# A change to a kernel

A Trainium2 kernel in Tile. Each change is traced through the code before it is run; then its result is given, and at the end why.

## The inputs

From the reference program:

~~~python
kernel_name = 'mk_perceiver_d2_seqx_r2_9d626f'
~~~

The reference program's inputs, by name, type and shape:

~~~text
x: float32 [8, 64, 512]
ctx_1024: float32 [8, 1601, 512]
mask_BxS2_bk0: bool [8, 1601]
L0_xattn_wq: float32 [512, 512]
L0_xattn_bq: float32 [512]
L0_xattn_wk: float32 [512, 512]
L0_xattn_bk: float32 [512]
L0_xattn_wv: float32 [512, 512]
L0_xattn_bv: float32 [512]
L0_xattn_wo: float32 [512, 512]
L0_xattn_bo: float32 [512]
L0_attn_Wq: float32 [16, 32, 32]
L0_attn_Wp: float32 [512, 512]
L0_attn_bp: float32 [512]
L0_ffn_gate_w: float32 [64, 512]
L0_ffn_gate_bias: float32 [64]
L0_ffn_Wg: float32 [64, 352, 512]
L0_ffn_Wu: float32 [64, 352, 512]
L0_ffn_Wd: float32 [64, 512, 352]
L0_ffn_Sg: float32 [704, 512]
L0_ffn_Su: float32 [704, 512]
L0_ffn_Sd: float32 [512, 704]
L1_xattn_Wq: float32 [512, 512]
L1_xattn_bq: float32 [512]
L1_xattn_Wkv: float32 [512, 1024]
L1_xattn_bkv: float32 [1024]
L1_xattn_Wo: float32 [512, 512]
L1_xattn_bo: float32 [512]
L1_attn_Wq: float32 [512, 512]
L1_attn_Wk: float32 [512, 512]
L1_attn_Wv: float32 [512, 512]
L1_attn_Wo: float32 [512, 512]
L1_attn_bo: float32 [512]
L1_ffn_rhs: float32 [512, 512]
~~~

## The kernel

This version passes the check below. Parts that the changes do not touch are left out, as marked.

~~~python
import math
from contextlib import ExitStack
import concourse.bass as bass
import concourse.tile as tile
from concourse import bass_isa, mybir
from concourse.masks import make_identity
from concourse._compat import with_exitstack
F32 = mybir.dt.float32
F32R = mybir.dt.float32r
BF16 = mybir.dt.bfloat16
F16 = mybir.dt.float16
I32 = mybir.dt.int32
U8 = mybir.dt.uint8
AF = mybir.ActivationFunctionType
ALU = mybir.AluOpType
AX = mybir.AxisListType
P = 128
B, S, D = 8, 64, 512
S2 = 1601
KEYS = 1608
H, HD = 16, 32
NT = B * S // P
NC = D // P
E, I = 64, 352
I_CHUNKS = ((0, 128), (128, 128), (256, 96))
NG, GS, TOPK_GROUP, TOPK = 8, 8, 4, 8
MAX_DOUBLES = B * S * TOPK // (P + 1)
MAX_SINGLES = E
UNITS = MAX_DOUBLES + MAX_SINGLES
TILES = 2 * MAX_DOUBLES + MAX_SINGLES
DOUBLES = (12, 14, 18, MAX_DOUBLES)
SINGLES = (40, 48, MAX_SINGLES)
ROUTED_SCALE = 2.5
NEG = -1.0e30
MAGIC = 12582912.0
LN_EPS = 1e-5
INV_SQRT_HD = 1.0 / math.sqrt(HD)
KEY_CHUNKS = tuple((k, 256) for k in range(0, 1280, 256)) + ((1280, KEYS - 1280),)
KEY_TILES = tuple((k, min(P, KEYS - k)) for k in range(0, KEYS, P))
SCORE_CHUNK = KEYS // 4
CHUNKS = [(b, i) for b in range(B) for i in range(len(KEY_CHUNKS))]
EARLY = 12
FILLED = 50
NKT = len(KEY_TILES)
# ... lines 45 to 75 left out
):
    nc = tc.nc
    def sbuf(name, bufs, side=None):
        return tc.tile_pool(name=name, bufs=bufs, side=side, reuse_waits="tile")
# ... lines 80 to 82 left out
    dram = ctx.enter_context(tc.tile_pool(name="dram", bufs=1, space=bass.MemoryType.DRAM))
    ps = ctx.enter_context(tc.tile_pool(name="ps", bufs=4, space=bass.MemoryType.PSUM))
    ps2 = ctx.enter_context(tc.tile_pool(name="ps2", bufs=2, space=bass.MemoryType.PSUM))
    def bank(name, shape=(P, 512)):
        return ps.tile(list(shape), F32, tag="mm", name=name)
    def two_banks(name):
        return ps2.tile([P, 2, 512], F32, tag="half", name=name)
    turn = [0]
    def evacuate(dst, src):
        turn[0] ^= 1
        if turn[0]:
            nc.vector.tensor_copy(dst, src)
        else:
            nc.scalar.copy(dst, src)
    xs = [const.tile([P, D], F32, tag=f"x{t}", name=f"x{t}") for t in range(NT)]
    biasT = const.tile([P, 4, NC], F32, tag="biasT", name="biasT")
    ident = const.tile([P, P], F32, tag="ident", name="ident")
    make_identity(nc, ident)
    power = const.tile([P, NT], F32, tag="power", name="power")
    nc.gpsimd.memset(power, -0.5)
    causal = const.tile([P, S], F32, tag="causal", name="causal")
    upper = const.tile([P, S], F32, tag="upper", name="upper")
# ... lines 105 to 116 left out
    before = const.tile([P, NG, NG], F32, tag="before", name="before")
# ... lines 118 to 127 left out
    yT = const.tile([P, NC, NT * P], F32, tag="yT", name="yT")
    def attention_pools(stack, layer):
        wp = stack.enter_context(sbuf(f"weights{layer}", 3 if layer == 0 else 4))
        qp = stack.enter_context(sbuf(f"q{layer}", 1))
        q = qp.tile([P, NC, B, 2, S], F32, tag="qbd", name=f"qbd{layer}")
        nc.gpsimd.memset(q.rearrange("p c b h q -> p (c b h q)"), 0.0)
        return wp, q
    o_dram = dram.tile([TILES, P, D], F32, name="o_dram")
    def clear_slots(zeros):
        at = [*range(2 * DOUBLES[0], 2 * MAX_DOUBLES), *range(2 * MAX_DOUBLES + SINGLES[0], TILES)]
        while at:
            n = 1
            while n < min(8, len(at)) and at[n] == at[0] + n:
                n += 1
            nc.sync.dma_start(
                out=o_dram[at[0] : at[0] + n].rearrange("j p d -> p j d"),
                in_=zeros.unsqueeze(1).to_broadcast([P, n, D]),
            )
            del at[:n]
            yield
    def load_w(src, name):
        t = wpool.tile([P, NC, D], F32, tag="w", name=name)
        nc.sync.dma_start(out=t, in_=src.rearrange("(c p) n -> p c n", p=P))
        return t
    def load_row(i, name):
        t = brow.tile([P, D], F32, tag="brow", name=name)
        nc.sync.dma_start(out=t, in_=bias_r[i : i + 1, :].partition_broadcast(P))
        return t
    spare = [iter(())]
    def meanwhile(n):
        for _ in range(n):
            next(spare[0], None)
    def layernorm(name, row_pool=None, both=False):
        mv = small.tile([P, NT, 2], F32, tag="mv", name=f"mv_{name}")
        for t in range(NT):
            st = small.tile([P, nc.vector.BN_STATS_DIM], F32, tag="bnst", name=f"st_{name}{t}")
            nc.vector.bn_stats(st, xs[t])
            nc.vector.bn_aggr(mv[:, t, :], st)
        rstd = small.tile([P, NT], F32, tag="rstd", name=f"rstd_{name}")
        nc.gpsimd.tensor_scalar(rstd, mv[:, :, 1], LN_EPS, None, ALU.add)
        nc.gpsimd.tensor_tensor(rstd, rstd, power, ALU.pow)
        meanwhile(2)
# ... lines 170 to 172 left out
        for t in range(NT):
            y = ypool.tile(
                [P, D], F32, tag="y", name=f"y_{name}{t}", bufs=NT if row_pool else 2
            )
            nc.vector.tensor_scalar(
                y, xs[t], mv[:, t, 0:1], rstd[:, t : t + 1], ALU.subtract, ALU.mult
            )
            rows.append(y)
            if row_pool is None or both:
                pt = bank(f"yTp_{name}{t}", (P, NC, P))
                for c in range(NC):
# ... lines 184 to 186 left out
        stack.close()
        return rows
    def normalise(t, y, name):
        mv = small.tile([P, 2], F32, tag="mv1", name=f"mv_{name}{t}")
        st = small.tile([P, nc.vector.BN_STATS_DIM], F32, tag="bnst", name=f"st_{name}{t}")
        nc.vector.bn_stats(st, xs[t])
        nc.vector.bn_aggr(mv, st)
        rstd = small.tile([P, 1], F32, tag="rstd1", name=f"rstd_{name}{t}")
        nc.gpsimd.tensor_scalar(rstd, mv[:, 1:2], LN_EPS, None, ALU.add)
        nc.gpsimd.tensor_tensor(rstd, rstd, power[:, 0:1], ALU.pow)
        nc.vector.tensor_scalar(y, xs[t], mv[:, 0:1], rstd, ALU.subtract, ALU.mult)
    def put_q(psum, c, bias):
        for i in range(4):
            r = slice(32 * i, 32 * i + 32)
            dst = qbd[r, c, :, i % 2, :]
            src = psum[r, :].rearrange("p (b q) -> p b q", b=B)
            if bias is None:
                evacuate(dst, src)
            elif i % 2:
                nc.vector.tensor_scalar(dst, src, bias[r, c : c + 1], None, ALU.add)
            else:
                nc.scalar.activation(dst, src, AF.Identity, bias=bias[r, c : c + 1], scale=1.0)
    def project_T(w, srcT, c, name):
        p = bank(name)
        for k in range(NC):
            nc.tensor.matmul(
                p,
                lhsT=w[:, k, c * P : (c + 1) * P],
                rhs=srcT[:, k, :],
                start=(k == 0),
                stop=(k == NC - 1),
            )
        return p
    def project(w, srcT, t, name):
        p = bank(name)
        for k in range(NC):
            nc.tensor.matmul(
                p,
                lhsT=srcT[:, k, t * P : (t + 1) * P],
                rhs=w[:, k, :],
                start=(k == 0),
                stop=(k == NC - 1),
            )
        return p
    def add_bias_to_x(row):
        for t in range(NT):
            nc.gpsimd.tensor_tensor(xs[t], xs[t], row, ALU.add)
    k_dram = dram.tile([B, NC, P, KEYS], F32, name="k_dram")
    v_dram = dram.tile([B, KEYS, D], F32, name="v_dram")
    w_int_dram = dram.tile([D, D], BF16, name="w_int_dram")
    w_scale_dram = dram.tile([P, D], F32, name="w_scale_dram")
    def split(dst_hi, dst_lo, src, low_engine):
        nc.scalar.copy(dst_hi, src)
        low_engine.tensor_tensor(dst_lo, src, dst_hi, ALU.subtract)
    def key_value_projector(kv, order):
        w_parts = []
        for i in range(2):
            parts = [kv.tile([P, NC, D], F32R, tag=f"w{i}{h}", name=f"w1kv{i}{h}_{order[0][0]}", bufs=1) for h in "hl"]
            for k in range(NC):
                raw = kv.tile(
# ... lines 247 to 257 left out
        def stage_chunk(b, i):
            k0, n = KEY_CHUNKS[i]
            raw = kv.tile([P, NC, n], F32, tag="ctx", name=f"ctx{b}_{i}", bufs=1)
            nc.sync.dma_start(
                out=raw, in_=ctxT[b, :, k0 : k0 + n].rearrange("(c p) k -> p c k", p=P)
            )
            hi = kv.tile([P, NC, n], F32R, tag="ctxh", name=f"ctxh{b}_{i}")
            lo = kv.tile([P, NC, n], F32R, tag="ctxl", name=f"ctxl{b}_{i}")
            split(hi, lo, raw, nc.gpsimd)
            staged[b, i] = hi, lo
        def project_chunk(b, i):
            k0, n = KEY_CHUNKS[i]
            hi, lo = staged.pop((b, i))
            kst = kv.tile([P, NC, n], F32, tag="kst", name=f"kst{b}_{i}", bufs=1)
            for c in range(NC):
                p = bank(f"k{b}_{i}_{c}")
                cs = slice(c * P, c * P + P)
                for k in range(NC):
                    for m, (w, x_) in enumerate(((wk_hi, hi), (wk_hi, lo), (wk_lo, hi))):
                        nc.tensor.matmul(
                            p[:, 0:n],
                            lhsT=w[:, k, cs],
                            rhs=x_[:, k, :],
                            start=(k == 0 and m == 0),
                            stop=(k == NC - 1 and m == 2),
                        )
                nc.scalar.activation(
                    kst[:, c, :], p[:, 0:n], AF.Identity, bias=biasT[:, BT_BK1, c : c + 1], scale=1.0
                )
                yield
            nc.sync.dma_start(
                out=k_dram[b, :, :, k0 : k0 + n].rearrange("c p k -> p c k"), in_=kst
            )
            nt = (n + P - 1) // P
            vst = kv.tile([P, nt, D], F32, tag="vst", name=f"vst{b}_{i}", bufs=1)
            for j in range(nt):
# ... lines 294 to 296 left out
                for k in range(NC):
                    for m, (x_, w) in enumerate(((hi, wv_hi), (hi, wv_lo), (lo, wv_hi))):
                        nc.tensor.matmul(
                            p[0:rows, :],
                            lhsT=x_[:, k, o : o + rows],
                            rhs=w[:, k, :],
                            start=(k == 0 and m == 0),
                            stop=(k == NC - 1 and m == 2),
                        )
                    if k == 1:
                        yield
                nc.vector.tensor_copy(vst[0:rows, j, :], p[0:rows, :])
                if j < nt - 1:
                    yield
            full = n // P
            nc.sync.dma_start(
# ... lines 313 to 315 left out
            if full < nt:
                nc.sync.dma_start(
                    out=v_dram[b, k0 + full * P : k0 + n, :], in_=vst[0 : n - full * P, full, :]
                )
            yield
        def project_all():
            stage_chunk(*order[0])
            for n, at in enumerate(order):
                for piece, _ in enumerate(project_chunk(*at)):
                    if piece == 1 and n + 1 < len(order):
                        stage_chunk(*order[n + 1])
                    yield
        return project_all()
    def short_weights(pool, q, kT, b0, scale, masked, name, bufs=2):
        sc = two_banks(f"sc_{name}")
        for par in range(2):
            r = slice(64 * par, 64 * par + 64)
            for c in range(NC):
                for b2 in range(2):
                    b = b0 + b2
                    o = c * P + b2 * S
                    nc.tensor.matmul(
                        sc[:, par, o : o + S],
                        lhsT=q[r, c, b, :, :].rearrange("p h q -> p (h q)"),
                        rhs=kT[r, c, b * S : (b + 1) * S],
                        start=True,
                        stop=True,
                    )
        src = sc.rearrange("p a (g k) -> p (a g) k", k=S)
        pr = pool.tile([P, 16, S], F32, tag="pr", name=f"pr_{name}", bufs=bufs)
        if masked:
            nc.vector.tensor_tensor(
                pr, src, causal.unsqueeze(1).to_broadcast([P, 16, S]), ALU.add
            )
            src = pr
        mx = small.tile([P, 16], F32, tag="mx", name=f"mx_{name}")
        nc.vector.tensor_reduce(mx, src, AX.X, ALU.max)
        nc.vector.tensor_tensor(pr, src, mx.unsqueeze(2).to_broadcast([P, 16, S]), ALU.subtract)
        nc.scalar.activation(pr, pr, AF.Exp, scale=scale)
        sm = small.tile([P, 16], F32, tag="sm", name=f"sm_{name}")
        nc.vector.tensor_reduce(sm, pr, AX.X, ALU.add)
        nc.vector.reciprocal(sm, sm)
        nc.vector.tensor_tensor(pr, pr, sm.unsqueeze(2).to_broadcast([P, 16, S]), ALU.mult)
        return pr
    def short_output(pool, pr, v, w_out, t, name, bufs=2):
        prT = pool.tile([P, 2, NC, P], F32, tag="prT", name=f"prT_{name}", bufs=bufs)
        for par in range(2):
            pt = bank(f"prTp_{name}{par}", (P, NC, P))
            for c in range(NC):
                g = 8 * par + 2 * c
                nc.tensor.transpose(
                    pt[:, c, :], pr[:, g : g + 2, :].rearrange("p g k -> p (g k)"), ident
                )
            evacuate(prT[:, par, :, :], pt)
        yield
        po = two_banks(f"po_{name}")
        for b2 in range(2):
            r = slice(64 * b2, 64 * b2 + 64)
            for c in range(NC):
                for i in range(4):
                    par, hh = i // 2, i % 2
                    h0 = c * P + 32 * i
                    nc.tensor.matmul(
                        po[32 * i : 32 * i + 32, b2, c * S : (c + 1) * S],
                        lhsT=v[r, h0 : h0 + 32],
                        rhs=prT[r, par, c, hh * S : (hh + 1) * S],
                        start=True,
                        stop=True,
                    )
        oT = pool.tile([P, NC, P], F32, tag="oT", name=f"oT_{name}", bufs=bufs)
        for b2 in range(2):
            evacuate(
                oT[:, :, b2 * S : (b2 + 1) * S],
                po[:, b2, 0 : NC * S].rearrange("p (c q) -> p c q", c=NC),
            )
        yield
        pp = project(w_out, oT, 0, f"pp_{name}")
        nc.vector.tensor_tensor(xs[t], pp, xs[t], ALU.add)
        yield
    def short_attention(pool, kT, vs, scale, masked, w_out, name):
        def weights_of(t):
            return short_weights(pool, qbd, kT, 2 * t, scale, masked, f"{name}{t}")
        after = weights_of(0)
        meanwhile(2)
        for t in range(NT):
            pr = after
            if t + 1 < NT:
                after = weights_of(t + 1)
                meanwhile(2)
            for _ in short_output(pool, pr, vs[t], w_out, t, f"{name}{t}"):
                meanwhile(1)
            next(clearing, None)
    early_kv = ExitStack()
    kv = early_kv.enter_context(sbuf("kv0", 2, "right"))
    zeros = kv.tile([P, D], F32, tag="zeros", name="zeros", bufs=1)
    nc.gpsimd.memset(zeros, 0.0)
    clearing = clear_slots(zeros)
    with ExitStack() as stack:
        wpool, qbd = attention_pools(stack, 0)
        pool = stack.enter_context(sbuf("att0", 1))
        w_k = wpool.tile([P, NC, D], F32, tag="w", name="w0k")
        cT = pool.tile([P, NC, B * S], F32, tag="cT", name="cT")
# ... lines 418 to 428 left out
        kT = pool.tile([P, NC, B * S], F32, tag="kT", name="kT0")
# ... lines 430 to 439 left out
        for c in range(NC):
            nc.scalar.activation(
                kT[:, c, :], kp[c], AF.Identity, bias=biasT[:, BT_BK0, c : c + 1], scale=1.0
            )
        vs = []
        for t in range(NT):
            p = project(w_v, cT, t, f"v0p{t}")
            v = pool.tile([P, D], F32, tag="v", name=f"v0_{t}", bufs=NT)
# ... lines 448 to 454 left out
        add_bias_to_x(bo)
        short_attention(pool, kT, vs, INV_SQRT_HD, True, w_o, "x0")
        w_q = wpool.tile([P, NC, P], F32, tag="bd", name="a0q", bufs=1)
        nc.gpsimd.memset(w_q.rearrange("p c n -> p (c n)"), 0.0)
# ... lines 459 to 466 left out
        kT = pool.tile([P, NC, B * S], F32, tag="kT", name="kT1")
        for c in range(NC):
            p = bank(f"q1p{c}")
            nc.tensor.matmul(p, lhsT=w_q[:, c, :], rhs=yT[:, c, :], start=True, stop=True)
            nc.scalar.copy(kT[:, c, :], p)
            put_q(p, c, None)
        vs = []
        for t in range(NT):
            p = bank(f"v1p{t}")
            for c in range(NC):
                nc.tensor.matmul(
                    p[:, c * P : (c + 1) * P],
                    lhsT=yT[:, c, t * P : (t + 1) * P],
                    rhs=w_q[:, c, :],
                    start=True,
                    stop=True,
                )
            v = pool.tile([P, D], F32, tag="v", name=f"v1_{t}", bufs=NT)
            evacuate(v, p)
            vs.append(v)
        add_bias_to_x(bo)
        short_attention(pool, kT, vs, math.sqrt(HD), False, w_o, "a0")
    late_kv = ExitStack()
    with ExitStack() as stack:
        found = stack.enter_context(sbuf("found", 1))
        AHEAD = 3
# ... lines 493 to 496 left out
        gate = rt.tile([P, NC, E], F32, tag="gate", name="gate", bufs=1)
        nc.sync.dma_start(out=gate, in_=gate_wT.rearrange("(c p) e -> p c e", p=P))
        gbias = rt.tile([P, E], F32, tag="gbias", name="gbias", bufs=1)
        nc.sync.dma_start(out=gbias, in_=gate_bias.partition_broadcast(P))
        rows = layernorm("n2", rt, True)
        y_dram = dram.tile([NT * P, D], F32, name="y_dram")
        for t in range(NT):
            nc.sync.dma_start(out=y_dram[t * P : (t + 1) * P, :], in_=rows[t])
        iota_r = rt.tile([P, P], F32, tag="iota_r", name="iota_r", bufs=1)
        nc.gpsimd.iota(
            iota_r, [[1, P]], base=0, channel_multiplier=0, allow_small_or_imprecise_dtypes=True
        )
        iota_h = rt.tile([P, P], F16, tag="iota_h", name="iota_h", bufs=1)
        nc.vector.tensor_copy(iota_h, iota_r)
        token = rt.tile([P, NT], F32, tag="token", name="token", bufs=1)
        nc.gpsimd.iota(
            token, [[P, NT]], base=0, channel_multiplier=1, allow_small_or_imprecise_dtypes=True
        )
        ones = rt.tile([P, P], F32, tag="ones", name="ones", bufs=1)
        nc.gpsimd.memset(ones, 1.0)
        earlier = rt.tile([P, P], F32, tag="earlier", name="earlier", bufs=1)
# ... lines 518 to 528 left out
        for t in range(NT):
# ... lines 530 to 538 left out
            scores = rt.tile([P, E], F32, tag="scores", name=f"scores{t}")
            nc.scalar.activation(scores, pl[:, 0:E], AF.Sigmoid)
            choice = rt.tile([P, NG, GS], F32, tag="choice", name=f"choice{t}")
            choice_f = choice.rearrange("p g j -> p (g j)")
            nc.vector.tensor_tensor(choice_f, scores, gbias, ALU.add)
            top = rt.tile([P, NG, 8], F32, tag="top", name=f"top{t}")
            for g in range(NG):
                nc.vector.max(top[:, g, :], choice[:, g, :])
            gsum = rt.tile([P, NG], F32, tag="gsum", name=f"gsum{t}")
# ... lines 548 to 550 left out
            better = rt.tile([P, NG, NG], F32, tag="better", name=f"better{t}")
            equal = rt.tile([P, NG, NG], F32, tag="equal", name=f"equal{t}")
# ... lines 553 to 556 left out
            gmask = rt.tile([P, NG], F32, tag="gmask", name=f"gmask{t}")
            nc.vector.tensor_reduce(gmask, better, AX.X, ALU.add)
            nc.vector.tensor_scalar(gmask, gmask, float(TOPK_GROUP), None, ALU.is_lt)
            nc.vector.tensor_tensor(
                choice, choice, gmask.unsqueeze(2).to_broadcast([P, NG, GS]), ALU.mult
            )
            nc.vector.tensor_scalar(choice_f, choice_f, 0.0, None, ALU.add)
            best = rt.tile([P, 8], F32, tag="best", name=f"best{t}")
            nc.vector.max(best, choice_f)
            rest = rt.tile([P, E], F32, tag="rest", name=f"rest{t}")
# ... lines 567 to 569 left out
            sel = rt.tile([P, E], F32, tag="sel", name=f"sel{t}", bufs=NT)
            nc.vector.tensor_tensor(sel, rest, choice_f, ALU.not_equal)
            rw = rt.tile([P, E], F32, tag="rw", name=f"rw{t}", bufs=NT)
            nc.vector.tensor_tensor(rw, sel, scores, ALU.mult)
            den = rt.tile([P, 1], F32, tag="den", name=f"den{t}")
            nc.vector.tensor_reduce(den, rw, AX.X, ALU.add)
            nc.vector.tensor_scalar(den, den, 1e-20, None, ALU.add)
            nc.vector.reciprocal(den, den)
            nc.vector.tensor_scalar(rw, rw, den, ROUTED_SCALE, ALU.mult, ALU.mult)
# ... lines 579 to 586 left out
        begun = rt.tile([E, NT], F32, tag="begun", name="begun")
        for i in range(NT):
            nc.vector.tensor_scalar(
                begun[:, i : i + 1], pc[0:E, 0:1], float(P * i), None, ALU.is_gt
            )
        n_units = rt.tile([E, 2], F32, tag="n_units", name="n_units")
        nc.vector.tensor_tensor(n_units[:, 0:1], begun[:, 1:2], begun[:, 3:4], ALU.add)
        odd = rt.tile([E, 2], F32, tag="odd", name="odd")
# ... lines 595 to 597 left out
        nc.tensor.matmul(
            pe[0:E, 0:2], lhsT=earlier[0:E, 0:E], rhs=n_units, start=True, stop=False
        )
        nc.tensor.matmul(pe[0:E, 0:2], lhsT=ident[0:E, 0:E], rhs=n_units, start=False, stop=True)
        upto = rt.tile([E, 2], F32, tag="upto", name="upto")
        nc.vector.tensor_copy(upto, pe[0:E, 0:2])
        passed = rt.tile([E, UNITS + 2], F32, tag="passed", name="passed", bufs=1)
        for i, (u0, u1) in enumerate(((0, MAX_DOUBLES), (MAX_DOUBLES, UNITS))):
            nc.vector.tensor_scalar(
                passed[:, u0:u1], iota_r[0:E, 0 : u1 - u0], upto[:, i : i + 1], None, ALU.is_ge
            )
        nc.vector.tensor_copy(passed[:, UNITS:], n_units)
        pm = bank("meta")
        nc.tensor.matmul(
            pm[0:1, 0 : UNITS + 2], lhsT=ones[0:E, 0:1], rhs=passed, start=True, stop=True
        )
        meta = found.tile([1, UNITS + 2], I32, tag="meta", name="meta")
        nc.vector.tensor_scalar(meta[:, 0:UNITS], pm[0:1, 0:UNITS], float(E - 1), None, ALU.min)
        nc.vector.tensor_copy(meta[:, UNITS:], pm[0:1, UNITS : UNITS + 2])
        lead = rt.tile([E, 2, P], F32, tag="lead", name="lead")
        nc.vector.tensor_copy(lead, n_units.unsqueeze(2).to_broadcast([E, 2, P]))
        pb = bank("base")
        for i, (of, m) in enumerate(((0, earlier), (1, earlier), (0, ident))):
            nc.tensor.matmul(
                pb[:, i * E : (i + 1) * E],
                lhsT=lead[:, of, :],
                rhs=m[0:E, 0:E],
                start=True,
                stop=True,
            )
        base = rt.tile([P, 3, E], F32, tag="base", name="base", bufs=1)
        nc.vector.tensor_scalar(base[:, 0], pb[:, 0:E], float(2 * P), 1.0, ALU.mult, ALU.add)
        nc.vector.tensor_scalar(base[:, 1], pb[:, 2 * E : 3 * E], float(2 * P), None, ALU.mult)
        nc.vector.tensor_scalar(
            base[:, 2],
# ... lines 633 to 640 left out
        slot = found.tile([P, NT, TOPK], I32, tag="slot", name="slot")
        share = found.tile([P, NT, TOPK], F32, tag="share", name="share")
        keys = []
        ptab = bank("ptab")
        for t in range(NT):
            pp = bank(f"pos{t}")
            for i in range(t + 1):
                nc.tensor.matmul(
                    pp[:, 0:E],
                    lhsT=earlier if i == t else ones,
                    rhs=chosen[i],
                    start=(i == 0),
                    stop=(i == t),
                )
            key = rt.tile([P, E], F32, tag="key", name=f"key{t}", bufs=NT)
# ... lines 656 to 661 left out
            s8 = rt.tile([P, TOPK], F32, tag="s8", name=f"s8_{t}", bufs=NT)
            nc.vector.max(s8, key)
            keys.append((key, s8))
            nc.vector.tensor_scalar(slot[:, t, :], s8, 1.0, None, ALU.subtract)
            jr = rt.tile([P, 2, TOPK], I32, tag="jr", name=f"jr{t}")
            nc.vector.tensor_scalar(jr[:, 0, :], slot[:, t, :], 7, None, ALU.logical_shift_right)
            nc.vector.tensor_scalar(jr[:, 1, :], slot[:, t, :], P - 1, None, ALU.bitwise_and)
            jrf = rt.tile([P, 2, TOPK], F16, tag="jrf", name=f"jrf{t}")
            nc.vector.tensor_copy(jrf, jr)
            in_row = rt.tile([P, TOPK, P], F16, tag="in_row", name=f"in_row{t}")
# ... lines 672 to 677 left out
            in_tile = rt.tile([P, TOPK, TILES], F16, tag="in_tile", name=f"in_tile{t}")
# ... lines 679 to 693 left out
        table = found.tile([P, TILES], I32, tag="table", name="table")
        nc.vector.tensor_copy(table, ptab[:, 0:TILES])
        for t, (key, s8) in enumerate(keys):
            match = rt.tile([P, TOPK, E], F32, tag="match", name=f"match{t}")
# ... lines 698 to 707 left out
        for _ in clearing:
            pass
        for _ in spare[0]:
# ... lines 711 to 715 left out
        def load_expert(e, name):
            at = bass.ds(e, 1)
            w = fetched.tile([P, 2 * NC * I + 2 * D], F32, tag="we", name=f"we{name}")
            nc.sync.dma_start(out=w, in_=we0[at].rearrange("o p n -> (o p) n"))
            w2 = fetched.tile([96, D], F32, tag="we2", name=f"we2{name}")
            nc.sync.dma_start(out=w2, in_=we1[at].rearrange("o p n -> (o p) n"))
            return w, w2
        def views(w, w2):
            n = NC * I
            g, u = (w[:, i * n : (i + 1) * n].rearrange("p (c n) -> p c n", c=NC) for i in range(2))
            return (g, u), (w[:, 2 * n : 2 * n + D], w[:, 2 * n + D :], w2)
        def fetch(unit):
            e = nc.sync.value_load(meta[0:1, unit : unit + 1], min_val=0, max_val=E - 1)
            raws[unit] = load_expert(e, f"_{unit}")
            for j in tiles_of(unit):
                xg = pool.tile([P, D], F32, tag="xg", name=f"xg{j}", bufs=AHEAD + 2)
                nc.gpsimd.indirect_dma_start(
                    out=xg,
                    out_offset=None,
                    in_=y_dram,
                    in_offset=bass.IndirectOffsetOnAxis(ap=table[:, j : j + 1], axis=0),
                )
                xgs[j] = xg
        def tiles_of(unit):
            if unit < MAX_DOUBLES:
                return 2 * unit, 2 * unit + 1
            return (unit + MAX_DOUBLES,)
        def split_weights(unit):
# ... lines 744 to 746 left out
            for h in "hl":
                w = pool.tile([P, n], F32R, tag=f"we_{h}", name=f"we_{h}{unit}")
                w2 = pool.tile([96, D], F32R, tag=f"we2_{h}", name=f"we2_{h}{unit}")
# ... lines 750 to 761 left out
        def turn_x(j):
            pt = bank(f"xTp{j}", (P, NC, P))
            x = xgs.pop(j)
            for c in range(NC):
                nc.tensor.transpose(pt[:, c, :], x[:, c * P : (c + 1) * P], ident)
            hi = pool.tile([P, NC, P], F32R, tag="xTh", name=f"xTh{j}")
            lo = pool.tile([P, NC, P], F32R, tag="xTl", name=f"xTl{j}")
            nc.scalar.copy(hi, pt)
            nc.vector.tensor_tensor(lo, pt, hi, ALU.subtract)
            xTs[j] = hi, lo
        def up(j, unit):
# ... lines 773 to 785 left out
            sg = pool.tile([P, I], F32, tag="sg", name=f"sg{j}")
            nc.scalar.activation(sg, gu[:, 0, 0:I], AF.Silu)
            h = pool.tile([P, I], F32, tag="h", name=f"h{j}")
            nc.vector.tensor_tensor(h, gu[:, 1, 0:I], sg, ALU.mult)
            hs[j] = h
        def turn_h(j):
            pt = bank(f"hTp{j}", (P, 3, P))
            for ic, (i0, n) in enumerate(I_CHUNKS):
                nc.tensor.transpose(pt[0:n, ic, :], hs[j][:, i0 : i0 + n], ident)
            hi = pool.tile([P, 3, P], F32R, tag="hTh", name=f"hTh{j}")
            lo = pool.tile([P, 3, P], F32R, tag="hTl", name=f"hTl{j}")
            for r, c in ((slice(0, P), slice(0, 2)), (slice(0, 96), slice(2, 3))):
                nc.scalar.copy(hi[r, c, :], pt[r, c, :])
                nc.vector.tensor_tensor(lo[r, c, :], pt[r, c, :], hi[r, c, :], ALU.subtract)
            hs[j] = hi, lo
        def down(j, unit):
# ... lines 802 to 813 left out
            o = pool.tile([P, D], F32, tag="o", name=f"o{j}", bufs=3)
            evacuate(o, po)
            nc.sync.dma_start(out=o_dram[j], in_=o)
        def work_on(units):
# ... lines 818 to 824 left out
            for n, (j, unit) in enumerate(tiles):
# ... lines 826 to 842 left out
                for _ in range(n_steps - n_steps // 2):
                    next(steps, None)
            down(*tiles[-1])
        counts = [
# ... lines 847 to 864 left out
        for part in range(4):
            cs = slice(P * part, P * part + P)
            w_f = pool.tile([P, NC, P], F32, tag="w_f", name=f"w_f{part}")
            nc.sync.dma_start(out=w_f, in_=rhs[:, cs].rearrange("(c p) n -> p c n", p=P))
            sc = pool.tile([P, 2, P], F32, tag="wsc", name=f"wsc{part}")
            nc.vector.tensor_reduce(
                sc[:, 1], w_f.rearrange("p c n -> p n c"), AX.X, ALU.max, apply_absolute_value=True
            )
            nc.gpsimd.partition_all_reduce(sc[:, 0], sc[:, 1], P, bass_isa.ReduceOp.max)
# ... lines 874 to 880 left out
            w8 = pool.tile([P, NC, P], BF16, tag="w8", name=f"w8_{part}")
# ... lines 882 to 886 left out
        def up_shared(i, hT):
            for ic, (i0, n) in enumerate(I_CHUNKS):
# ... lines 889 to 899 left out
                sg = pool.tile([P, NT * P], F32, tag="sgs", name=f"sgs{i}_{ic}")
                nc.scalar.activation(sg[0:n, :], pg[0:n, :], AF.Silu)
                nc.vector.tensor_tensor(hT[0:n, ic, :], pu[0:n, :], sg[0:n, :], ALU.mult)
        def down_shared(i, hT):
            for t in range(NT):
                for ic, (_, n) in enumerate(I_CHUNKS):
                    nc.tensor.matmul(
                        acc[t // 2][:, t % 2, :],
                        lhsT=hT[0:n, ic, t * P : (t + 1) * P],
                        rhs=shared[i][1][ic][0:n, :],
                        start=(i == 0 and ic == 0),
                        stop=(i == 1 and ic == 2),
                    )
        shared = [views(*load_expert(E + i, f"s{i}")) for i in range(2)]
        hTs = []
        for i in range(2):
            hTs.append(pool.tile([P, 3, NT * P], F32, tag="hTs", name=f"hTs{i}", bufs=1))
            up_shared(i, hTs[i])
            down_shared(i, hTs[i])
        for t in range(NT):
            for k in range(TOPK):
                og = pool.tile([P, D], F32, tag="og", name=f"og{t}_{k}", bufs=8)
                nc.gpsimd.indirect_dma_start(
                    out=og,
                    out_offset=None,
                    in_=o_dram.rearrange("j p d -> (j p) d"),
                    in_offset=bass.IndirectOffsetOnAxis(ap=slot[:, t, k : k + 1], axis=0),
# ... lines 927 to 932 left out
    with ExitStack() as stack:
        pool = stack.enter_context(sbuf("att1", 2))
        fold = pool.tile([P, 64], F32, tag="fold", name="fold", bufs=1)
        nc.vector.tensor_tensor(fold, ident[:, 0:64], ident[:, 64:P], ALU.add)
        q_hi, q_lo = [], []
        for i in range(2):
            h = pool.tile([P, 8, 2, S], F32R, tag=f"q_hi{i}", name=f"q_hi{i}", bufs=1)
            nc.gpsimd.memset(h.rearrange("p a h q -> p (a h q)").bitcast(F32), 0.0)
            l = pool.tile([P, NC, 2, S], F32R, tag=f"q_lo{i}", name=f"q_lo{i}", bufs=1)
# ... lines 942 to 944 left out
        qT = pool.tile([P, NC, B, S], F32, tag="qT", name="qT", bufs=1)
# ... lines 946 to 948 left out
        def split_queries(b):
# ... lines 950 to 959 left out
            m8 = pool.tile([P, KEYS], U8, tag="m8", name=f"m8_{b}", bufs=1)
            nc.sync.dma_start(out=m8, in_=mask[b : b + 1, :].partition_broadcast(P))
            mb = pool.tile([P, KEYS], BF16, tag="mb", name=f"mb_{b}")
# ... lines 963 to 965 left out
        def load_unit(b, c):
            kr = pool.tile([P, KEYS], F32, tag="kr", name=f"kr{b}_{c}", bufs=1)
            nc.sync.dma_start(out=kr, in_=k_dram[b, c])
            vr = pool.tile([P, NKT, 2, 64], F32, tag="vr", name=f"vr{b}_{c}", bufs=1)
# ... lines 970 to 980 left out
        def split_pair(b, pair):
            c, par = pair // 2, pair % 2
            kr, vr = raws[b, c]
            last = KEYS - (NKT - 1) * P
            k = pool.tile([P, KEYS], F32R, tag="ks", name=f"ks{b}_{pair}", bufs=3)
            own = slice(64 * par, 64 * par + 64)
            other = slice(64 - 64 * par, P - 64 * par)
            nc.scalar.copy(k[own], kr[own])
            low = nc.gpsimd if (b, pair) >= slots[FILLED] else nc.vector
            low.tensor_tensor(k[other], kr[own], k[own], ALU.subtract)
            v = pool.tile([P, NKT, 2, 64], F32R, tag="vs", name=f"vs{b}_{pair}", bufs=3)
            for r, j in ((slice(0, P), slice(0, NKT - 1)), (slice(0, last), slice(NKT - 1, NKT))):
                split(v[r, j, 0, :], v[r, j, 1, :], vr[r, j, par], nc.gpsimd)
            units[b, pair] = k, v
        def score(b, pair, half):
            c, par = pair // 2, pair % 2
            own = slice(64 * par, 64 * par + 64)
            k = units[b, pair][0]
            if half == 0:
                probs[b, pair] = (
                    pool.tile([P, KEYS], F32, tag="s", name=f"s{b}_{pair}"),
                    small.tile([P, 2], F32, tag="mx2", name=f"mx{b}_{pair}"),
                )
            s, mx = probs[b, pair]
            sc = two_banks(f"sc{b}_{pair}_{half}")
            h0 = 2 * half * SCORE_CHUNK
            for q in range(2):
                at = slice(h0 + q * SCORE_CHUNK, h0 + (q + 1) * SCORE_CHUNK)
                nc.tensor.matmul(
                    sc[:, q, 0:SCORE_CHUNK],
                    lhsT=q_hi[b % 2][:, pair].rearrange("p h q -> p (h q)"),
                    rhs=k[:, at],
                    start=True,
                    stop=False,
                )
                nc.tensor.matmul(
                    sc[:, q, 0:SCORE_CHUNK],
                    lhsT=q_lo[b % 2][own, c].rearrange("p h q -> p (h q)"),
                    rhs=k[own, at],
                    start=False,
                    stop=True,
                )
            at = slice(h0, h0 + 2 * SCORE_CHUNK)
            nc.vector.tensor_tensor_reduce(
                out=s[:, at].rearrange("p (a k) -> p a k", a=2),
                in0=sc[:, :, 0:SCORE_CHUNK],
                in1=masks[b][:, at].rearrange("p (a k) -> p a k", a=2),
                scale=1.0,
                scalar=-3.0e38,
                op0=ALU.add,
                op1=ALU.max,
                accum_out=mx[:, half : half + 1],
            )
        def exponentiate(b, pair):
            s, mx = probs[b, pair]
            nmx = small.tile([P, 1], F32, tag="nmx", name=f"nmx{b}_{pair}")
            nc.vector.tensor_scalar(nmx, mx[:, 0:1], mx[:, 1:2], -INV_SQRT_HD, ALU.max, ALU.mult)
            den = small.tile([P, 1], F32, tag="den2", name=f"den{b}_{pair}")
            nc.scalar.activation(s, s, AF.Exp, bias=nmx, scale=INV_SQRT_HD, accum_out=den)
            probs[b, pair] = s, den
        groups = [list(enumerate(KEY_TILES))[j0 : j0 + 4] for j0 in range(0, NKT, 4)]
        def turn_s(b, pair, g):
            group = groups[g]
            s = probs[b, pair][0]
            pt = bank(f"sTp{b}_{pair}_{g}", (P, 4, P))
            for j, (k0, n) in group:
                nc.tensor.transpose(pt[0:n, j % 4, :], s[:, k0 : k0 + n], ident)
            n, m = group[-1][1][1], len(group)
            sT = pool.tile([P, 4, 2, P], F32R, tag="sT", name=f"sT{b}_{pair}_{g}", bufs=3)
            split(sT[0:n, 0:m, 0, :], sT[0:n, 0:m, 1, :], pt[0:n, 0:m, :], nc.vector)
            turned[b, pair, g] = sT
        def weigh(b, pair, g):
            sT = turned.pop((b, pair, g))
            if g == 0:
                sums[b, pair] = bank(f"po{b}_{pair}")
            for j, (_, n) in groups[g]:
                nc.tensor.matmul(
                    sums[b, pair][:, 0 : 2 * P],
                    lhsT=units[b, pair][1][0:n, j].rearrange("p a d -> p (a d)"),
                    rhs=sT[0:n, j % 4].rearrange("p a q -> p (a q)"),
                    start=(j == 0),
                    stop=(j == NKT - 1),
                )
        def add_parts(b, pair):
            ot = pool.tile([P, 2, P], F32, tag="o", name=f"o{b}_{pair}")
            nc.scalar.copy(ot.rearrange("p a q -> p (a q)"), sums[b, pair][:, 0 : 2 * P])
            sums[b, pair] = sums[b, pair], ot
        def put_heads(b, pair):
            po, ot = sums.pop((b, pair))
            den = probs.pop((b, pair))[1]
            pq = po[:, 2 * P : 2 * P + 64]
            for i in range(2):
                nc.tensor.matmul(pq, lhsT=ot[:, i], rhs=fold, start=(i == 0), stop=(i == 1))
            nc.vector.reciprocal(den, den)
            for hh in range(2):
                r = slice(S * hh, S * hh + S)
                d0 = 64 * pair + HD * hh
                nc.vector.scalar_tensor_tensor(
                    heads[b][r, pair, :],
                    pq[r, HD * hh : HD * hh + HD],
                    den[r, :],
                    bv[r, d0 : d0 + HD],
                    ALU.mult,
                    ALU.add,
                )
            del units[b, pair]
        def merge_heads(b):
            if b % 2 == 0:
                oTs[b // 2] = pool.tile([P, 2, 2, P], F32, tag="oT1", name=f"oT1_{b}")
            oT = oTs[b // 2]
            pt = bank(f"oTp{b}", (P, 2, P))
            for g in range(2):
                nc.tensor.transpose(
                    pt[:, g, :],
                    heads[b][:, 4 * g : 4 * g + 4, :].rearrange("p a d -> p (a d)"),
                    ident,
                )
            q0 = (b % 2) * S
            for g in range(2):
                evacuate(
                    oT[:, g, :, q0 : q0 + S], pt[:, g, :].rearrange("p (h q) -> p h q", h=2)
                )
            if b % 2:
                t = b // 2
                pp = project(wo1, oT.rearrange("p g h q -> p (g h) q"), 0, f"pp1_{t}")
                nc.vector.tensor_tensor(xs[t], pp, xs[t], ALU.add)
        heads = {}
        oTs = {}
        pieces_of = [NC + 2 * ((n + P - 1) // P) for _, n in KEY_CHUNKS]
        done = sum(pieces_of[i] for _, i in CHUNKS[:EARLY])
        total = sum(pieces_of[i] for _, i in CHUNKS)
        n_finish = 7 + 17 * (NT - 1)
        last = ExitStack()
        final = {}
        def prepare_finish():
            fp = final["pool"] = last.enter_context(sbuf("finish", 1, "right"))
            for n, src in (("q", a1q), ("k", a1k), ("v", a1v), ("o", a1o)):
                w = final[n] = fp.tile([P, NC, D], F32, tag=f"w{n}", name=f"a1{n}")
                nc.sync.dma_start(out=w, in_=src.rearrange("(c p) n -> p c n", p=P))
            bo = load_row(BR_BO2, "bo2")
            for t in range(NT):
                final["bo", t] = bo
            yield
            qb = final["qbd"] = fp.tile([P, NC, 2, 2, S], F32, tag="qbd", name="qbd3")
            nc.gpsimd.memset(qb.rearrange("p c b h q -> p (c b h q)"), 0.0)
            w_int = final["w_int"] = fp.tile([P, NC, D], BF16, tag="w_int", name="w_int")
            nc.sync.dma_start(out=w_int, in_=w_int_dram.rearrange("(c p) n -> p c n", p=P))
            w_scale = final["w_scale"] = fp.tile([P, D], F32, tag="w_scale", name="w_scale")
            nc.sync.dma_start(out=w_scale, in_=w_scale_dram)
            for _ in range(6):
                yield
        def finish(t):
            fp, qb = final["pool"], final["qbd"]
            y = fp.tile([P, D], F32, tag="y", name=f"y4_{t}", bufs=2)
            normalise(t, y, "n4")
            yield
            yield
            pt = bank(f"y4T{t}", (P, NC, P))
            for c in range(NC):
                nc.tensor.transpose(pt[:, c, :], y[:, c * P : (c + 1) * P], ident)
            y4T = fp.tile([P, NC, P], F32, tag="y4T", name=f"y4T{t}")
            evacuate(y4T, pt)
            yield
            def transposed(w, name):
                p = bank(name, (P, NC, P))
                for c in range(NC):
                    for k in range(NC):
                        nc.tensor.matmul(
                            p[:, c, :],
                            lhsT=w[:, k, c * P : (c + 1) * P],
                            rhs=y4T[:, k, :],
                            start=(k == 0),
                            stop=(k == NC - 1),
                        )
                return p
            p = transposed(final["q"], f"q3p{t}")
            for i in range(4):
                r = slice(32 * i, 32 * i + 32)
                evacuate(qb[r, :, :, i % 2, :], p[r].rearrange("p c (b q) -> p c b q", b=2))
            yield
            kT = fp.tile([P, NC, P], F32, tag="kT", name=f"kT3_{t}")
            evacuate(kT, transposed(final["k"], f"k3p{t}"))
            yield
            v = fp.tile([P, D], F32, tag="v", name=f"v3_{t}")
            evacuate(v, project(final["v"], y4T, 0, f"v3p{t}"))
            nc.gpsimd.tensor_tensor(xs[t], xs[t], final["bo", t], ALU.add)
            yield
            pr = short_weights(fp, qb, kT, 0, INV_SQRT_HD, True, f"a1{t}", 1)
            yield
            yield
            yield
            yield from short_output(fp, pr, v, final["o"], t, f"a1{t}", 1)
            y = fp.tile([P, D], F32, tag="y", name=f"y5_{t}", bufs=2)
            normalise(t, y, "n5")
            scale = small.tile([P, 1], F32, tag="yscale", name=f"yscale{t}")
            nc.vector.tensor_reduce(scale, y, AX.X, ALU.max, apply_absolute_value=True)
            nc.vector.tensor_scalar(scale, scale, 1e-12, 1.0 / 127.0, ALU.max, ALU.mult)
            inv = small.tile([P, 1], F32, tag="yinv", name=f"yinv{t}")
            nc.vector.reciprocal(inv, scale)
            nc.vector.tensor_scalar(y, y, inv, 127.0, ALU.mult, ALU.min)
            nc.vector.tensor_scalar(y, y, -127.0, MAGIC, ALU.max, ALU.add)
            nc.vector.tensor_scalar(y, y, MAGIC, None, ALU.subtract)
            yield
            yield
            pt = bank(f"qTp{t}", (P, NC, P))
            for c in range(NC):
                nc.tensor.transpose(pt[:, c, :], y[:, c * P : (c + 1) * P], ident)
            q8 = fp.tile([P, NC, P], BF16, tag="q8", name=f"q8_{t}")
            nc.scalar.copy(q8, pt)
            yield
            pp = project(final["w_int"], q8, 0, f"pf{t}")
            nc.vector.scalar_tensor_tensor(y, pp, scale, final["w_scale"], ALU.mult, ALU.mult)
            nc.vector.tensor_tensor(y, y, xs[t], ALU.add)
            nc.sync.dma_start(out=out[t * P : (t + 1) * P, :], in_=y)
            yield
        def all_pieces():
            yield from pieces
            late_kv.close()
            yield from prepare_finish()
            for t in range(NT - 1):
                yield from finish(t)
        stream = all_pieces()
        def fill(n):
            nonlocal done
            for _ in range(n):
                next(stream, None)
                done += 1
        layernorm("n3")
        with sbuf("wq1", 1) as qpool:
            for half in range(2):
                w_q = qpool.tile([P, NC, 2 * P], F32, tag="wq", name=f"w1q{half}")
                cs = slice(half * 2 * P, (half + 1) * 2 * P)
                nc.sync.dma_start(out=w_q, in_=w1q[:, cs].rearrange("(c p) n -> p c n", p=P))
                for c in range(2):
                    nc.scalar.activation(
# ... lines 1216 to 1218 left out
                        bias=biasT[:, BT_BQ1, 2 * half + c : 2 * half + c + 1],
                        scale=1.0,
                    )
        bo = load_row(BR_BO1, "bo1")
# ... lines 1223 to 1225 left out
        probs, turned, sums = {}, {}, {}
        slots = [(b, pair) for b in range(B) for pair in range(8)]
        fill(20)
        n_early = done
        def ahead(n):
            if n < len(slots):
                b, pair = slots[n]
                if pair == 0:
                    split_queries(b)
                if pair % 2 == 0:
                    load_unit(b, pair // 2)
        ahead(0)
        split_pair(*slots[0])
        ahead(1)
        split_pair(*slots[1])
        ahead(2)
        for half in range(2):
            score(*slots[0], half)
        exponentiate(*slots[0])
        for n, now in enumerate(slots):
            b, pair = now
            if pair == 0:
                heads[b] = pool.tile([P, 8, HD], F32, tag="heads", name=f"heads{b}")
            if n < FILLED:
                goal = n_early + (n + 1) * (total - n_early) // FILLED
            else:
                goal = total + (n + 1 - FILLED) * n_finish // (len(slots) - 1 - FILLED)
            n_fill = goal - done
            def part(i):
                fill(n_fill * (i + 1) // 6 - n_fill * i // 6)
            after = slots[n + 1] if n + 1 < len(slots) else None
            if after:
                score(*after, 0)
            part(0)
            if after:
                score(*after, 1)
                exponentiate(*after)
            turn_s(*now, 0)
            part(1)
            turn_s(*now, 1)
            weigh(*now, 0)
            if n + 2 < len(slots):
                split_pair(*slots[n + 2])
            ahead(n + 3)
            part(2)
            turn_s(*now, 2)
            turn_s(*now, 3)
            weigh(*now, 1)
            part(3)
            weigh(*now, 2)
            weigh(*now, 3)
            add_parts(*now)
            part(4)
            put_heads(*now)
            if pair == 7:
                merge_heads(b)
            part(5)
        for _ in finish(NT - 1):
            pass
        last.close()
def _laid_out(a):
    import numpy as np
    a = {k: np.asarray(v) for k, v in a.items()}
    f = np.ascontiguousarray
    z = {}
    z["x"] = f(a["x"].reshape(B * S, D))
    pad = KEYS - S2
    z["ctxT"] = np.pad(a["ctx_1024"].transpose(0, 2, 1), ((0, 0), (0, 0), (0, pad)))
    z["ctx0T"] = f(a["ctx_1024"][:, :S].transpose(2, 0, 1).reshape(D, B * S))
    z["mask"] = np.pad(a["mask_BxS2_bk0"], ((0, 0), (0, pad)), constant_values=True)
    cols = [a["L0_xattn_bq"], a["L0_xattn_bk"], a["L1_xattn_bq"], a["L1_xattn_bkv"][:D]]
    z["bias_t"] = f(np.stack([c.reshape(NC, P).T for c in cols], 1))
# ... lines 1298 to 1315 left out
    def up(w, shared):
        w = np.concatenate([w, shared.reshape(2, I, D)])
        return f(w.transpose(0, 2, 1).reshape(E + 2, NC, P, I).transpose(0, 2, 1, 3))
    wd = np.concatenate([a["L0_ffn_Wd"], a["L0_ffn_Sd"].reshape(D, 2, I).transpose(1, 0, 2)])
    wd = wd.transpose(0, 2, 1)
# ... lines 1321 to 1337 left out
    z["rhs"] = f(a["L1_ffn_rhs"])
    return z
def kernel(**inputs):
    import numpy as np
    import concourse.bacc as bacc
    from concourse.bass_utils import run_bass_kernel_spmd
    nc = bacc.Bacc("TRN2", target_bir_lowering=False, num_devices=1)
    arrays, args = {}, []
    for name, a in _laid_out(inputs).items():
        arrays[f"in_{name}"] = a
        dt = mybir.dt.from_np(a.dtype)
        args.append(nc.dram_tensor(f"in_{name}", a.shape, dt, kind="ExternalInput").ap())
    out = nc.dram_tensor("out_0", (B * S, D), F32, kind="ExternalOutput").ap()
    with tile.TileContext(nc) as tc:
        perceiver(tc, *args, out)
    r = run_bass_kernel_spmd(nc, [arrays], core_ids=[0])
    return np.asarray(r.results[0]["out_0"]).reshape(B, S, D)
~~~

## The check

Each version is built for the chip and then run in the instruction-level simulator with its race detector on. The run must end, and the outputs must be finite and agree with the reference within bounds. A version can fail by a data race, a semaphore race, a deadlock, NaN or inf, wrong values, a read of memory that it has not written, or a refusal by the build. The simulator fills memory that was never written with NaN and refuses most reads of bytes that still belong to an earlier tile. Tile gives a tile its slot at its first write; tiles of one tag take their slots in the order in which the code first writes them, while other ready work may be reordered; a deadlock over slots is found when the kernel is built.

## Change 1, to the kernel above

~~~diff
--- before.py
+++ after.py
@@ -348,13 +348,16 @@
                 pr, src, causal.unsqueeze(1).to_broadcast([P, 16, S]), ALU.add
             )
             src = pr
+            yield
         mx = small.tile([P, 16], F32, tag="mx", name=f"mx_{name}")
         nc.vector.tensor_reduce(mx, src, AX.X, ALU.max)
         nc.vector.tensor_tensor(pr, src, mx.unsqueeze(2).to_broadcast([P, 16, S]), ALU.subtract)
         nc.scalar.activation(pr, pr, AF.Exp, scale=scale)
+        yield
         sm = small.tile([P, 16], F32, tag="sm", name=f"sm_{name}")
         nc.vector.tensor_reduce(sm, pr, AX.X, ALU.add)
         nc.vector.reciprocal(sm, sm)
+        yield
         nc.vector.tensor_tensor(pr, pr, sm.unsqueeze(2).to_broadcast([P, 16, S]), ALU.mult)
         return pr
     def short_output(pool, pr, v, w_out, t, name, bufs=2):
@@ -394,7 +397,12 @@
         yield
     def short_attention(pool, kT, vs, scale, masked, w_out, name):
         def weights_of(t):
-            return short_weights(pool, qbd, kT, 2 * t, scale, masked, f"{name}{t}")
+            steps = short_weights(pool, qbd, kT, 2 * t, scale, masked, f"{name}{t}")
+            while True:
+                try:
+                    next(steps)
+                except StopIteration as end:
+                    return end.value
         after = weights_of(0)
         meanwhile(2)
         for t in range(NT):
@@ -1109,7 +1117,7 @@
         pieces_of = [NC + 2 * ((n + P - 1) // P) for _, n in KEY_CHUNKS]
         done = sum(pieces_of[i] for _, i in CHUNKS[:EARLY])
         total = sum(pieces_of[i] for _, i in CHUNKS)
-        n_finish = 7 + 17 * (NT - 1)
+        n_finish = 7 + 19 * (NT - 1)
         last = ExitStack()
         final = {}
         def prepare_finish():
@@ -1165,13 +1173,15 @@
             evacuate(v, project(final["v"], y4T, 0, f"v3p{t}"))
             nc.gpsimd.tensor_tensor(xs[t], xs[t], final["bo", t], ALU.add)
             yield
-            pr = short_weights(fp, qb, kT, 0, INV_SQRT_HD, True, f"a1{t}", 1)
-            yield
+            pr = yield from short_weights(
+                fp, qb, kT, 0, INV_SQRT_HD, True, f"a1{t}", 1
+            )
             yield
             yield
             yield from short_output(fp, pr, v, final["o"], t, f"a1{t}", 1)
             y = fp.tile([P, D], F32, tag="y", name=f"y5_{t}", bufs=2)
             normalise(t, y, "n5")
+            yield
             scale = small.tile([P, 1], F32, tag="yscale", name=f"yscale{t}")
             nc.vector.tensor_reduce(scale, y, AX.X, ALU.max, apply_absolute_value=True)
             nc.vector.tensor_scalar(scale, scale, 1e-12, 1.0 / 127.0, ALU.max, ALU.mult)
@@ -1242,6 +1252,7 @@
         for half in range(2):
             score(*slots[0], half)
         exponentiate(*slots[0])
+        turn_s(*slots[0], 0)
         for n, now in enumerate(slots):
             b, pair = now
             if pair == 0:
@@ -1253,33 +1264,39 @@
             n_fill = goal - done
             def part(i):
                 fill(n_fill * (i + 1) // 6 - n_fill * i // 6)
-            after = slots[n + 1] if n + 1 < len(slots) else None
+            before_, after = slots[n - 1] if n else None, slots[n + 1] if n + 1 < len(slots) else None
             if after:
                 score(*after, 0)
             part(0)
+            if before_:
+                put_heads(*before_)
+            turn_s(*now, 1)
             if after:
                 score(*after, 1)
                 exponentiate(*after)
-            turn_s(*now, 0)
             part(1)
-            turn_s(*now, 1)
             weigh(*now, 0)
             if n + 2 < len(slots):
                 split_pair(*slots[n + 2])
             ahead(n + 3)
+            if before_ and pair == 0:
+                merge_heads(b - 1)
+            turn_s(*now, 2)
             part(2)
-            turn_s(*now, 2)
+            weigh(*now, 1)
             turn_s(*now, 3)
-            weigh(*now, 1)
             part(3)
             weigh(*now, 2)
+            if after:
+                turn_s(*after, 0)
+            part(4)
             weigh(*now, 3)
             add_parts(*now)
-            part(4)
-            put_heads(*now)
-            if pair == 7:
-                merge_heads(b)
             part(5)
+        put_heads(*slots[-1])
+        merge_heads(B - 1)
+        for _ in stream:
+            pass
         for _ in finish(NT - 1):
             pass
         last.close()
~~~

### Trace

**1. Hunks, in order.**
- `short_weights`: three `yield`s, after the masked add, the `AF.Exp` and the reciprocal. Touches `sc` (ps2 tag "half"), `pr`, `mx`, `sm`.
- `weights_of`: drives the generator to its end and returns `end.value`.
- `n_finish`: 17 becomes 19 per finish.
- `finish`: `pr = yield from short_weights(...)`, one bare `yield` gone, one `yield` added after `normalise(t, y, "n5")`.
- Before the loop: `turn_s(*slots[0], 0)` (ps tag "mm", tag "sT").
- Loop: `put_heads` and `merge_heads` move into the next iteration, `turn_s(after, 0)` comes early, turns and weighs are respaced.
- After the loop: last `put_heads`, `merge_heads(B - 1)`, a drain of `stream`.

**2. Generator protocol.** With any `yield` in its body, `short_weights` is a generator in the unmasked case too. The printed callers are `weights_of` and `finish`. The first loops `next(steps)` until `StopIteration` and returns `end.value`, which is `pr`. The second takes `pr` from `yield from`. Both then hand a tile, not a generator, to `short_output`. In `short_attention` nothing is interleaved, so its instruction order is as before.

**3. Is a PSUM tile held across the new yields?** In `finish`, `masked` is True: the add reads `src` from `sc`, then `src = pr` precedes the first `yield`. The last access to `sc` is therefore before the suspension, and the two "half" slots are free for `score`. The tiles of `short_weights` that stay live are `pr` (one buffer in `fp`), `mx` and `sm`. The stream runs one `finish` at a time, and `finish(NT - 1)` starts after it, so no second `pr`, `mx` or `sm` user interleaves.

**4. Yield count.** The old `finish` has 2 + 1 + 1 + 1 + 1 = 6 up to `v`, then 3, 3 from `short_output`, 2, 1, 1: 16, against a constant of 17. The three surplus calls met `next(stream, None)` on an exhausted stream and did nothing. The new one has 6 + 3 + 2 + 3 + 1 + 2 + 1 + 1 = 19, and `prepare_finish` has 1 + 6 = 7. So `7 + 19 * 3` = 64 is exact. At n = 62 the goal is total + 13·64//13 = total + 64. At n = 63 the goal is four beyond, which are no-ops except for ending the generator; the explicit drain covers any remainder.

**5. Loop by hand, dictionary entries.**
- Start: slot 0 is scored and exponentiated, so `probs[0]` is `(s, den)`, and `turn_s(slot 0, 0)` reads finished `s`.
- n = 0: `before_` is None. Slot 1 is scored, `turn_s(0,1)`, exponentiate slot 1, `weigh(0,0)` pops the pre-loop entry, turn 2, `weigh 1`, turn 3, `weigh 2`, `turn_s(1,0)`, `weigh 3`, `add_parts(0)`.
- n = 8: `put_heads` for (0,7) completes `heads[0]`; later `merge_heads(0)` runs because `pair == 0`. All eight `put_heads` of b = 0 come earlier in code.
- n = 63: `after` is None, slot 62 is put. After the loop slot 63 is put and `merge_heads(7)` runs.

Each `turned` key is made once and popped once. `units[b, pair]` is deleted in `put_heads`, after its `weigh(…, 3)`. `probs` is popped after the last `turn_s`.

**6. Does "sT" with `bufs=3` overflow?** After turn 1 tiles 0 and 1 are live; `weigh 0` ends one; turn 2 gives 1 and 2; after `weigh 1`, turn 3 gives 2 and 3; after `weigh 2`, the next slot's 0 gives 3 and 0'. At most two are live in code order, and three slots serve them.

**7. Other SBUF tags over the longer lifetimes.**
- "den2": den of n-1 now lives until `put_heads(*before_)`, which stands before `exponentiate(*after)` makes den of n+1. Two live at most, the number the old order already needed.
- "s", two buffers: s of n+1 is first written in iteration n, after `turn_s(n-1, 3)`.
- "o": `ot` of n-1 is read in `put_heads` before `add_parts(n)` makes the next.
- "ks" and "vs", three buffers: `split_pair(n+2)` follows the last weigh of n-1.
- "heads", two buffers: `heads[b]` is first written in iteration n+1 by its own `put_heads`, after `merge_heads(b-1)` in iteration n.

**8. Could four "mm" banks deadlock with `po` held into the next iteration?** `po` of n-1 lives from `weigh(…, 0)` to `put_heads` after `part(0)`. `po` of n opens in `weigh(*now, 0)`, later in code, so two sums never overlap there. A value projection in `project_chunk` can hold one bank across `if k == 1: yield`. The remaining users (`turn_s`, key projections, `merge_heads`, `finish`) fill and empty a bank without a yield between. In `merge_heads` `pt` is evacuated before `pp`. The peak in code order is `po`, a value bank and one transient: three of four. Because first writes in a tag follow code order, the earliest unfinished instruction always finds a slot whose holders are all earlier and can finish. That closes the question.

**9. Accumulation bits in `po`.** `put_heads` writes columns 256:320 with `start=True`, which per the Trainium skill's PSUM page clears bits, not data, over the whole bank. Columns 0:256 had ended with `stop=(j == NKT - 1)` and were copied to `ot`. The `pq` matmuls read `ot`, so they wait for that ScalarE copy, and nothing accumulates into 0:256 again. Different engines on this bank are ordered by those tile dependencies.

**10. Does `finish(t)` read `xs[t]` before the deferred merge updates it?** Fills reach `finish` only from n = 50. `xs[2]` is updated by `merge_heads(5)`, now at n = 48, and `xs[0]`, `xs[1]` earlier still. `xs[3]` is updated by `merge_heads(7)` after the loop, ahead of `finish(3)`. Every reader follows its writer in code, and Tile derives the waits.

**11. Left-out lines.** Parts of `split_queries`, `load_unit` and `project_chunk` are unseen. Their calls keep their order relative to `score` and `split_pair`, so the mask, query and raw-key reuse is not altered by the printed change.

**12. Weighing.** No operand, shape, dtype or space request changes; only order and lifetimes do. The riskiest new access is the late use of `po` by `put_heads(*before_)`; it is closed by standing before `weigh(*now, 0)` with four "mm" banks. The early `sT` is next, closed by `bufs=3`. The forecast is that the version builds, ends and agrees with the reference.

Verdict before the run: it passes the check (chance of passing: 91 in 100).

### Result

The version passed the check.

## Why change 1 passed

A near version produced NaN or inf:

~~~text
output 0 (8, 64, 512): relative error nan (under 2e-2 is asked for); farthest at (4, 0, 0): nan for 0.6668293476104736; 65536 of 262144 elements are not finite
~~~

From that version to this one:

~~~diff
--- before.py
+++ after.py
@@ -1118,5 +1118,5 @@
         done = sum(pieces_of[i] for _, i in CHUNKS[:EARLY])
         total = sum(pieces_of[i] for _, i in CHUNKS)
-        n_finish = 7 + 17 * (NT - 1)
+        n_finish = 7 + 19 * (NT - 1)
         last = ExitStack()
         final = {}
@@ -1296,4 +1296,6 @@
         put_heads(*slots[-1])
         merge_heads(B - 1)
+        for _ in stream:
+            pass
         for _ in finish(NT - 1):
             pass
~~~

The near version broke at the count that drives the finishing stream. The new `finish` has 6 + 3 + 2 + 3 + 1 + 2 + 1 + 1 = 19 yields, and its `dma_start(out=out[...])` stands before the last one. With `n_finish = 7 + 19 * (NT - 1)` = 64, iteration 62 brings the goal to total + 64, just enough for `prepare_finish` and `finish(0)` to `finish(2)`. `for _ in stream` would take any remainder.

The near version kept `7 + 17 * (NT - 1)` = 58 and had no drain. Its last goal is total + 14·58//13 = total + 62. After 7 + 19 + 19 = 45, `finish(2)` gets 17 advances and stops at its seventeenth yield, before the `qTp` transposes, `q8` and the store. `finish(NT - 1)` is a separate generator and still writes tile 3.

The message fits exactly: 128 rows × 512 = 65536 elements, and the element it names, (4, 0, 0), is the first of tile 2 (batches 4 and 5). Those output rows were never written, and the simulator's fill is NaN. The rule comes from the code: a generator emits only the instructions its calls reach. The fill value is given by the check's description.

On a chip. No chip run of this version is shown, and a pass in the simulator leaves that open.

The trace in hindsight. Step 4 decided it: it recounted 19 and 64 and named the drain, and the near run, which lost tile 2 alone, is consistent with that count. One slip stands there: "The three surplus calls" compares only the constants. The old loop's last goal is total + 62 against 7 + 16·3 = 55, so seven calls were surplus; the passing result is untouched. Step 3 has a smaller slip: `mx` is made after the first new `yield` and last read before the second, so it is not live across any of them; of the tiles of `short_weights` only `pr` and, at the third, `sm` are, and the conclusion stands. Step 12 ranks the late `po` as the riskiest access, while the near run failed on the stream count; no run shows `po` failing. Step 7's "den2" claim does not need the left-out buffer count of `small`, since the old order, which passed, already held two; step 11 rests on unseen lines by its own words. The pass settles the doubts on "mm" banks and "sT" slots for the build and simulator.

To carry over. When yields are added to a generator that is advanced by a computed number of calls, recount its yields against that number and check that the last store is reached, or that a drain follows the loop.
